# DLRM tower: where feature 10 changes from row gather to one-hot lookup, and the tensor-engine order around the third batch chunk

A Trainium2 kernel in raw Bass, reviewed for correctness before it was run.

## The reference

~~~python
import numpy as np
import jax
import jax.numpy as jnp
def _softmax(x, axis=-1):
    return jax.nn.softmax(x, axis=axis)
def _gelu(x):
    return jax.nn.gelu(x, approximate=True)
def _silu(x):
    return jax.nn.silu(x)
def _sigmoid(x):
    return jax.nn.sigmoid(x)
def _layernorm(x, axis=-1, eps=1e-05):
    m = jnp.mean(x, axis=axis, keepdims=True)
    v = jnp.var(x, axis=axis, keepdims=True)
    return (x - m) / jnp.sqrt(v + eps)
def _scatter_add(tgt, idx, src, axis=0):
    return tgt.at[idx].add(src)
def _segment_sum(src, seg, n):
    return jax.ops.segment_sum(src, seg, n)
kernel_name = 'mk_dlrm_tower_d1_rec_r8_f4bc77'
def setup_inputs(seed: int=0):
    np.random.seed(seed)
    _w = jnp.asarray
    def _rec_inputs():
        import jax
        import jax.numpy as jnp
        _tk = jax.random.key(seed)
        dense_ctx = jax.random.normal(jax.random.fold_in(_tk, 190), (512, 16), jnp.float32)
        ids = jnp.stack([jax.random.randint(jax.random.fold_in(_tk, 200 + f), (512,), 0, v, jnp.int32) for f, v in enumerate([1000, 1250, 125000, 12500, 1000, 1250, 1250, 1250, 1000, 12500, 1000, 1000, 1000, 12500, 1000, 1000, 1250, 12500, 1000, 1000, 12500, 1250, 1000, 12500, 1000, 1000, 12500])], axis=1)
        tbl_0 = 0.05 * jax.random.normal(jax.random.fold_in(_tk, 500 + 0), (1000, 128), jnp.float32)
        tbl_1 = 0.05 * jax.random.normal(jax.random.fold_in(_tk, 500 + 1), (1250, 128), jnp.float32)
        tbl_2 = 0.05 * jax.random.normal(jax.random.fold_in(_tk, 500 + 2), (125000, 128), jnp.float32)
        tbl_3 = 0.05 * jax.random.normal(jax.random.fold_in(_tk, 500 + 3), (12500, 128), jnp.float32)
        tbl_4 = 0.05 * jax.random.normal(jax.random.fold_in(_tk, 500 + 4), (1000, 128), jnp.float32)
        tbl_5 = 0.05 * jax.random.normal(jax.random.fold_in(_tk, 500 + 5), (1250, 128), jnp.float32)
        tbl_6 = 0.05 * jax.random.normal(jax.random.fold_in(_tk, 500 + 6), (1250, 128), jnp.float32)
        tbl_7 = 0.05 * jax.random.normal(jax.random.fold_in(_tk, 500 + 7), (1250, 128), jnp.float32)
        tbl_8 = 0.05 * jax.random.normal(jax.random.fold_in(_tk, 500 + 8), (1000, 128), jnp.float32)
        tbl_9 = 0.05 * jax.random.normal(jax.random.fold_in(_tk, 500 + 9), (12500, 128), jnp.float32)
        tbl_10 = 0.05 * jax.random.normal(jax.random.fold_in(_tk, 500 + 10), (1000, 128), jnp.float32)
        tbl_11 = 0.05 * jax.random.normal(jax.random.fold_in(_tk, 500 + 11), (1000, 128), jnp.float32)
        tbl_12 = 0.05 * jax.random.normal(jax.random.fold_in(_tk, 500 + 12), (1000, 128), jnp.float32)
        tbl_13 = 0.05 * jax.random.normal(jax.random.fold_in(_tk, 500 + 13), (12500, 128), jnp.float32)
        tbl_14 = 0.05 * jax.random.normal(jax.random.fold_in(_tk, 500 + 14), (1000, 128), jnp.float32)
        tbl_15 = 0.05 * jax.random.normal(jax.random.fold_in(_tk, 500 + 15), (1000, 128), jnp.float32)
        tbl_16 = 0.05 * jax.random.normal(jax.random.fold_in(_tk, 500 + 16), (1250, 128), jnp.float32)
        tbl_17 = 0.05 * jax.random.normal(jax.random.fold_in(_tk, 500 + 17), (12500, 128), jnp.float32)
        tbl_18 = 0.05 * jax.random.normal(jax.random.fold_in(_tk, 500 + 18), (1000, 128), jnp.float32)
        tbl_19 = 0.05 * jax.random.normal(jax.random.fold_in(_tk, 500 + 19), (1000, 128), jnp.float32)
        tbl_20 = 0.05 * jax.random.normal(jax.random.fold_in(_tk, 500 + 20), (12500, 128), jnp.float32)
        tbl_21 = 0.05 * jax.random.normal(jax.random.fold_in(_tk, 500 + 21), (1250, 128), jnp.float32)
        tbl_22 = 0.05 * jax.random.normal(jax.random.fold_in(_tk, 500 + 22), (1000, 128), jnp.float32)
        tbl_23 = 0.05 * jax.random.normal(jax.random.fold_in(_tk, 500 + 23), (12500, 128), jnp.float32)
        tbl_24 = 0.05 * jax.random.normal(jax.random.fold_in(_tk, 500 + 24), (1000, 128), jnp.float32)
        tbl_25 = 0.05 * jax.random.normal(jax.random.fold_in(_tk, 500 + 25), (1000, 128), jnp.float32)
        tbl_26 = 0.05 * jax.random.normal(jax.random.fold_in(_tk, 500 + 26), (12500, 128), jnp.float32)
        _rk = jax.random.fold_in(_tk, 7)
        W_top1 = 0.0521996 * jax.random.normal(jax.random.fold_in(_tk, 801), (367, 512), jnp.float32)
        W_top2 = 0.0441942 * jax.random.normal(jax.random.fold_in(_tk, 802), (512, 256), jnp.float32)
        W_top3 = 0.0625 * jax.random.normal(jax.random.fold_in(_tk, 803), (256, 1), jnp.float32)
        b_top1 = jnp.zeros((512,), jnp.float32)
        b_top2 = jnp.zeros((256,), jnp.float32)
        return (dense_ctx, ids, tbl_0, tbl_1, tbl_2, tbl_3, tbl_4, tbl_5, tbl_6, tbl_7, tbl_8, tbl_9, tbl_10, tbl_11, tbl_12, tbl_13, tbl_14, tbl_15, tbl_16, tbl_17, tbl_18, tbl_19, tbl_20, tbl_21, tbl_22, tbl_23, tbl_24, tbl_25, tbl_26, W_top1, b_top1, W_top2, b_top2, W_top3)
    dense_ctx, ids, tbl_0, tbl_1, tbl_2, tbl_3, tbl_4, tbl_5, tbl_6, tbl_7, tbl_8, tbl_9, tbl_10, tbl_11, tbl_12, tbl_13, tbl_14, tbl_15, tbl_16, tbl_17, tbl_18, tbl_19, tbl_20, tbl_21, tbl_22, tbl_23, tbl_24, tbl_25, tbl_26, W_top1, b_top1, W_top2, b_top2, W_top3 = _rec_inputs()
    def _L0_rec_setup():
        import jax, jax.numpy as jnp
        import numpy as np
        NUM_FEAS = 27
        key = jax.random.key(seed)
        inputs = jax.random.normal(key, (4096, NUM_FEAS, 128), dtype=jnp.float32)
        return {'inputs': inputs}
    _L0_rec_all = _L0_rec_setup()
    _L0_rec_in = {k: v for k, v in _L0_rec_all.items() if k in ()}
    del _L0_rec_all
    return {'dense_ctx': dense_ctx, 'ids': ids, 'tbl_0': tbl_0, 'tbl_1': tbl_1, 'tbl_2': tbl_2, 'tbl_3': tbl_3, 'tbl_4': tbl_4, 'tbl_5': tbl_5, 'tbl_6': tbl_6, 'tbl_7': tbl_7, 'tbl_8': tbl_8, 'tbl_9': tbl_9, 'tbl_10': tbl_10, 'tbl_11': tbl_11, 'tbl_12': tbl_12, 'tbl_13': tbl_13, 'tbl_14': tbl_14, 'tbl_15': tbl_15, 'tbl_16': tbl_16, 'tbl_17': tbl_17, 'tbl_18': tbl_18, 'tbl_19': tbl_19, 'tbl_20': tbl_20, 'tbl_21': tbl_21, 'tbl_22': tbl_22, 'tbl_23': tbl_23, 'tbl_24': tbl_24, 'tbl_25': tbl_25, 'tbl_26': tbl_26, 'W_top1': W_top1, 'b_top1': b_top1, 'W_top2': W_top2, 'b_top2': b_top2, 'W_top3': W_top3}
def reference(dense_ctx, ids, tbl_0, tbl_1, tbl_2, tbl_3, tbl_4, tbl_5, tbl_6, tbl_7, tbl_8, tbl_9, tbl_10, tbl_11, tbl_12, tbl_13, tbl_14, tbl_15, tbl_16, tbl_17, tbl_18, tbl_19, tbl_20, tbl_21, tbl_22, tbl_23, tbl_24, tbl_25, tbl_26, W_top1, b_top1, W_top2, b_top2, W_top3):
    import jax
    import jax.numpy as jnp
    def _L0_rec_ref(inputs):
        import jax, jax.numpy as jnp
        import numpy as np
        NUM_FEAS = 27
        n = inputs.shape[1]
        dot = jnp.einsum('bnd,bmd->bnm', inputs, inputs)
        iu, ju = jnp.triu_indices(n, k=1)
        return dot[:, iu, ju]
    e = jnp.stack([tbl_0[ids[:, 0]], tbl_1[ids[:, 1]], tbl_2[ids[:, 2]], tbl_3[ids[:, 3]], tbl_4[ids[:, 4]], tbl_5[ids[:, 5]], tbl_6[ids[:, 6]], tbl_7[ids[:, 7]], tbl_8[ids[:, 8]], tbl_9[ids[:, 9]], tbl_10[ids[:, 10]], tbl_11[ids[:, 11]], tbl_12[ids[:, 12]], tbl_13[ids[:, 13]], tbl_14[ids[:, 14]], tbl_15[ids[:, 15]], tbl_16[ids[:, 16]], tbl_17[ids[:, 17]], tbl_18[ids[:, 18]], tbl_19[ids[:, 19]], tbl_20[ids[:, 20]], tbl_21[ids[:, 21]], tbl_22[ids[:, 22]], tbl_23[ids[:, 23]], tbl_24[ids[:, 24]], tbl_25[ids[:, 25]], tbl_26[ids[:, 26]]], axis=1)
    z = _L0_rec_ref(e)
    z = z.reshape(z.shape[0], -1)
    h = jnp.concatenate([z, dense_ctx], axis=1)
    h = jnp.maximum(h @ W_top1 + b_top1, 0.0)
    h = jnp.maximum(h @ W_top2 + b_top2, 0.0)
    y = h @ W_top3
    return y
_drawn_inputs = setup_inputs
def setup_inputs(seed=0):
    import zlib
    import numpy as np
    out = dict(_drawn_inputs(seed))
    spreads = {'b_top1': (0.0, 0.1), 'b_top2': (0.0, 0.1)}
    factors = {}
    for name, (base, spread) in spreads.items():
        noise = np.random.default_rng([zlib.crc32(name.encode()), seed]).standard_normal(out[name].shape)
        drawn = base * np.exp(spread * noise) if base else spread * noise
        out[name] = jnp.asarray(drawn.astype(out[name].dtype))
    for name, factor in factors.items():
        out[name] = (out[name] * factor).astype(out[name].dtype)
    return out
~~~

## The kernel before

This version passed the check below.

~~~python
from contextlib import ExitStack
import concourse.bass as bass
from concourse import mybir
NF = 27
P = 128
ONE_HOT = (11, 12, 14, 15, 18, 19, 24, 25, 10)
FIRST_CHUNK = {10: 1}
def dlrm_tower(nc, dense_ctx, ids, tables, w_top1, b_top1, w_top2, b_top2, w_top3, out):
    fp32 = mybir.dt.float32
    fp32r = mybir.dt.float32r
    fp16 = mybir.dt.float16
    u32 = mybir.dt.uint32
    ACT = mybir.ActivationFunctionType
    ALU = mybir.AluOpType
    B, ND = dense_ctx.shape
    D = tables[0].shape[1]
    H1, H2 = w_top1.shape[1], w_top2.shape[1]
    CH = B // P
    PAD = 32
    NS = P // PAD
    NG = P // NS
    LIVE = P - PAD + NF
    STEP = 8
    NSTEP = NG // STEP
    QF = 4
    NT = len(ONE_HOT)
    FROM = [FIRST_CHUNK.get(f, 0) for f in ONE_HOT]
    GATHERED = [[f for f in range(NF) if f not in ONE_HOT or c < FIRST_CHUNK.get(f, 0)] for c in range(CH)]
    BATCHES = [[fs[i:i + QF] for i in range(0, len(fs), QF)] for fs in GATHERED]
    NB = len(BATCHES[0])
    V = tables[ONE_HOT[0]].shape[0]
    KT = 8
    VP = V // KT
    VP16 = VP // 16 * 16
    WARM = (4, 2, 2)
    RING = 8
    EARLY = 2 * NB
    NK = (NF - 1) // 2
    PITCH = NF + NK
    KC = 3
    NR = NF // KC
    NP = NR * NK
    SPARE = P - NP
    DENSE = [range(0, SPARE), range(SPARE, ND), range(ND, ND)]
    KROWS = [NP + len(r) for r in DENSE]
    O1, O2 = H1 // P, H2 // P
    def runs(features):
        found = []
        for i, f in enumerate(features):
            if found and f == found[-1][1] + found[-1][2]:
                found[-1][2] += 1
            else:
                found.append([i, f, 1])
        return found
    def pair_row(n, m):
        return n * NF - n * (n + 1) // 2 + (m - n - 1)
    def w1_pieces():
        for n in range(NF - 1):
            count = min(NK, NF - 1 - n)
            yield pair_row(n, n + 1), count, n // NR, NK * (n % NR), 1
        for m in range(NK):
            for c in range(KC):
                lo, hi = max(m + NF - NK, c * NR), min(NF, (c + 1) * NR)
                if lo < hi:
                    k = m + NF - 1 - lo
                    yield pair_row(m, lo), hi - lo, c, NK * (lo - c * NR) + k, NK - 1
        for c, r in enumerate(DENSE):
            if len(r):
                yield NF * (NF - 1) // 2 + r.start, len(r), c, NP, 1
    W1_PIECES = list(w1_pieces())
    ctx = ExitStack()
    with ctx:
        def sb(name, shape, dt=fp32):
            return ctx.enter_context(nc.sbuf_tensor(name, shape, dt))
        def ps(name, shape):
            return ctx.enter_context(nc.psum_tensor(name, shape, fp32))
        def sem(name):
            return ctx.enter_context(nc.semaphore(name))
        ids_sb = sb("ids_sb", [P, CH, NF], u32)
        rows = [sb(f"rows{i}", [P, len(GATHERED[0]), D]) for i in range(2)]
        rows_t = sb("rows_t", [D, CH, NG, NS, PAD])
        table = [sb(f"table{i}", [VP, KT, D]) for i in range(3)]
        table_hi = [sb(f"table_hi{i}", [VP, KT, D], fp32r) for i in range(3)]
        table_lo = [sb(f"table_lo{i}", [VP, KT, D], fp32r) for i in range(2)]
        one_hot = sb("one_hot", [VP, RING, B], fp32r)
        id_less_row = sb("id_less_row", [VP, NT, B], fp16)
        ids_f = sb("ids_f", [P, CH, NT])
        ids_t = sb("ids_t", [NT, B], fp16)
        pick = sb("pick", [NT, NT], fp16)
        first_row = sb("first_row", [P, 1])
        dots = sb("dots", [P, NF, NG])
        sym = sb("sym", [P, PAD, PITCH])
        pairs = sb("pairs", [P, NF, NK])
        z_t = sb("z_t", [P, CH, KC, P])
        h1 = sb("h1", [P, 2, O1, P])
        h2 = sb("h2", [P, 2, O2, P])
        y_sb = sb("y_sb", [P, CH])
        w1_sb = sb("w1_sb", [P, KC, H1])
        w2_sb = sb("w2_sb", [P, O1, H2])
        w3_sb = sb("w3_sb", [P, O2])
        b1_sb = sb("b1_sb", [P, O1])
        b2_sb = sb("b2_sb", [P, O2])
        dense_sb = sb("dense_sb", [P, CH, ND])
        dense_t = sb("dense_t", [ND, CH, P])
        ident = sb("ident", [P, P])
        nothing = sb("nothing", [P, 512], mybir.dt.bfloat16)
        ps_t = [ps(f"ps_t{i}", [P, QF, P]) for i in range(2)]
        ps_g = [ps(f"ps_g{i}", [P, STEP, P]) for i in range(2)]
        ps_rows = [ps_g[0][:, 0:4, :], ps_g[0][:, 4:8, :]]
        ps_ids = [ps_g[1][:, 0:4, :], ps_g[1][:, 4:8, :]]
        ps_act = ps("ps_act", [P, 4, P])
        ps_dve = ps("ps_dve", [P, 4, P])
        def mlp_banks(c):
            return (ps_act, ps_dve) if c < CH - 1 else (ps_g[0][:, 0:4, :], ps_g[0][:, 4:8, :])
        def ps_z(c):
            first, second = mlp_banks(c)
            return first[0:NP, 0:1, :], second[0:NP, 0:KC - 1, :]
        def ps_h(c, k, outputs):
            return mlp_banks(c)[k // (outputs // 2)][:, k % (outputs // 2), :]
        def ps_y(c):
            return mlp_banks(c)[0][:, 3, 0:1]
        Z_CHUNKS = [range(0, 1), range(1, KC)]
        Z_AT = NB - 2
        pads = rows_t[:, :, :, :, NF:PAD].rearrange("d c g s f -> d c (g s) f")
        sym_pairs = sym[:].rearrange("p n m -> p (n m)")[:, 1:1 + NF * (PITCH + 1)].rearrange(
            "p (n k) -> p n k", k=PITCH + 1)[:, :, 0:NK]
        ids_loaded = sem("ids_loaded")
        gathered = [[sem(f"gathered{i}_{q}") for q in range(NB)] for i in range(2)]
        dense_loaded = sem("dense_loaded")
        w1_loaded = sem("w1_loaded")
        w23_loaded = sem("w23_loaded")
        biases_loaded = sem("biases_loaded")
        ident_cleared = sem("ident_cleared")
        ident_ready = sem("ident_ready")
        nothing_ready = sem("nothing_ready")
        pads_ready = sem("pads_ready")
        dots_cleared = sem("dots_cleared")
        dense_transposed = sem("dense_transposed")
        dense_copied = sem("dense_copied")
        dense_placed = sem("dense_placed")
        rows_transposed = sem("rows_transposed")
        ids_converted = sem("ids_converted")
        ids_transposed = sem("ids_transposed")
        ids_t_ready = sem("ids_t_ready")
        pick_ready = sem("pick_ready")
        first_row_ready = sem("first_row_ready")
        ids_spread = sem("ids_spread")
        id_less_row_ready = sem("id_less_row_ready")
        table_loaded = [sem(f"table_loaded{i}") for i in range(3)]
        hi_ready = sem("hi_ready")
        lo_ready = sem("lo_ready")
        one_hot_ready = sem("one_hot_ready")
        one_hot_used = sem("one_hot_used")
        looked_up_copied = sem("looked_up_copied")
        products_done = sem("products_done")
        dots_by_dve = sem("dots_by_dve")
        dots_by_act = sem("dots_by_act")
        sym_blocks = sem("sym_blocks")
        pairs_ready = sem("pairs_ready")
        columns_repeated = sem("columns_repeated")
        z_transposed = sem("z_transposed")
        z_first = sem("z_first")
        z_rest = sem("z_rest")
        rows_t_copied = sem("rows_t_copied")
        layer1_done = sem("layer1_done")
        h1_first = sem("h1_first")
        h1_second = sem("h1_second")
        layer2_done = sem("layer2_done")
        h2_by_act = sem("h2_by_act")
        h2_by_dve = sem("h2_by_dve")
        layer3_done = sem("layer3_done")
        y_copied = sem("y_copied")
        out_stored = sem("out_stored")
        block = ctx.enter_context(nc.Block())
        @block.sync
        def _(sp):
            sp.dma_start(ids_sb[:], ids.rearrange("(p c) f -> p c f", c=CH)).then_inc(ids_loaded, 16)
            pieces = list(W1_PIECES)
            def load_w1(count):
                for row, count, c, p0, step in [pieces.pop(0) for _ in range(min(count, len(pieces)))]:
                    sp.dma_start(w1_sb[p0:p0 + step * (count - 1) + 1:step, c, :],
                                 w_top1[row:row + count, :]).then_inc(w1_loaded, 16)
            for t, f in enumerate(ONE_HOT):
                if t >= 3:
                    sp.wait_ge(lo_ready, t - 2)
                rows_of = tables[f].rearrange("(p k) d -> p k d", k=KT)
                sp.dma_start(table[t % 3][0:VP16], rows_of[0:VP16]).then_inc(table_loaded[t % 3], 16)
                sp.dma_start(table[t % 3][VP16:VP], rows_of[VP16:VP]).then_inc(table_loaded[t % 3], 16)
                if t == 1:
                    sp.dma_start(dense_sb[:], dense_ctx.rearrange("(p c) f -> p c f", c=CH)).then_inc(dense_loaded, 16)
                if t >= 2:
                    load_w1(6)
            load_w1(len(pieces))
            sp.dma_start(w2_sb[:], w_top2.rearrange("(p k) n -> p k n", k=O1)).then_inc(w23_loaded, 16)
            sp.dma_start(w3_sb[:], w_top3.rearrange("(p k) o -> p (k o)", k=O2)).then_inc(w23_loaded, 16)
            sp.dma_start(b1_sb[:], b_top1.rearrange("(p k) -> p k", k=O1)).then_inc(biases_loaded, 16)
            sp.dma_start(b2_sb[:], b_top2.rearrange("(p k) -> p k", k=O2)).then_inc(biases_loaded, 16)
            sp.wait_ge(dense_copied, 1)
            for k, r in enumerate(DENSE):
                if len(r):
                    sp.dma_start(z_t[NP:NP + len(r), :, k, :],
                                 dense_t[r.start:r.stop, :, :]).then_inc(dense_placed, 16)
            sp.wait_ge(y_copied, CH)
            sp.dma_start(out.rearrange("(p c) o -> p (c o)", c=CH), y_sb[:]).then_inc(out_stored, 16)
            sp.wait_ge(out_stored, 16)
        @block.gpsimd
        def _(pool):
            nc.gpsimd.memset(ident[:], 0.0).then_inc(ident_cleared, 1)
            pool.wait_ge(ident_cleared, 1)
            nc.gpsimd.affine_select(out=ident[:], in_=ident[:], compare_op=ALU.not_equal, fill=1.0, base=0,
                                    pattern=[[-1, P]], channel_multiplier=1).then_inc(ident_ready, 1)
            nc.gpsimd.iota(first_row[:], pattern=[[0, 1]], base=0, channel_multiplier=-KT,
                           allow_small_or_imprecise_dtypes=True).then_inc(first_row_ready, 1)
            nc.gpsimd.memset(pads[:, CH // 2:CH], 0.0).then_inc(pads_ready, 1)
            pool.wait_ge(ids_loaded, 16)
            for c in range(CH):
                for q, fs in enumerate(BATCHES[c]):
                    if c >= 2:
                        pool.wait_ge(rows_transposed, NB * (c - 2) + q + 1)
                    for i, f in enumerate(fs):
                        nc.gpsimd.indirect_dma_start(
                            out=rows[c % 2][:, QF * q + i, :], out_offset=None, in_=tables[f],
                            in_offset=bass.IndirectOffsetOnAxis(ap=ids_sb[:, c, f:f + 1], axis=0),
                        ).then_inc(gathered[c % 2][q], 16)
        def copy_dots(copy, c, j, s):
            q = slice(PAD * s, PAD * s + NF)
            return copy(dots[q, :, STEP * j:STEP * (j + 1)].rearrange("n m g -> n g m"),
                        ps_g[(NSTEP * c + j) % 2][q, :, NF * s:NF * (s + 1)])
        def repeat_columns(copy):
            return copy(sym[:, NF - NK:NF, NF:PITCH], sym[:, NF - NK:NF, 0:NK])
        @block.scalar
        def _(act):
            copy = nc.scalar.copy
            def copy_z(c):
                act.wait_ge(z_transposed, 2 * c + 1)
                copy(z_t[0:NP, c, 0:1, :], ps_z(c)[0]).then_inc(z_first, 1)
            def relu1(c):
                if c == 0:
                    act.wait_ge(biases_loaded, 32)
                act.wait_ge(layer1_done, O1 * c + O1 // 2)
                for k in range(0, O1 // 2):
                    last = nc.scalar.activation(h1[:, c % 2, k, :], ps_h(c, k, O1), ACT.Relu, bias=b1_sb[:, k:k + 1])
                last.then_inc(h1_first, 1)
            def relu1_second(c):
                act.wait_ge(layer1_done, O1 * (c + 1))
                for k in range(O1 // 2, O1):
                    last = nc.scalar.activation(h1[:, c % 2, k, :], ps_h(c, k, O1), ACT.Relu, bias=b1_sb[:, k:k + 1])
                last.then_inc(h1_second, 1)
            def relu2(c):
                act.wait_ge(layer2_done, 2 * c + 1)
                for k in range(0, O2 // 2):
                    last = nc.scalar.activation(h2[:, c % 2, k, :], ps_h(c, k, O2), ACT.Relu, bias=b2_sb[:, k:k + 1])
                last.then_inc(h2_by_act, 1)
            def relu2_second(c):
                act.wait_ge(layer2_done, 2 * c + 2)
                for k in range(O2 // 2, O2):
                    last = nc.scalar.activation(h2[:, c % 2, k, :], ps_h(c, k, O2), ACT.Relu, bias=b2_sb[:, k:k + 1])
                last.then_inc(h2_by_dve, 1)
            def copy_y(c):
                act.wait_ge(layer3_done, c + 1)
                copy(y_sb[:, c:c + 1], ps_y(c)).then_inc(y_copied, 1)
            def split_hi(t):
                act.wait_ge(table_loaded[t % 3], 32 * (t // 3 + 1))
                if t >= 3:
                    act.wait_ge(one_hot_used, KT * (t - 2))
                copy(table_hi[t % 3][:], table[t % 3][:]).then_inc(hi_ready, 1)
            def subtract_first_row(t):
                act.wait_ge(ids_spread, t + 1)
                nc.scalar.activation(id_less_row[:, t, P * FROM[t]:],
                                     ps_ids[t % 2][0:VP, FROM[t]:, :].rearrange("p c b -> p (c b)"),
                                     ACT.Identity, bias=first_row[0:VP, 0:1]).then_inc(id_less_row_ready, 1)
            def copy_looked_up(t):
                act.wait_ge(one_hot_used, KT * (t + 1))
                copy(rows_t[:, FROM[t]:, :, :, ONE_HOT[t]].rearrange("d c g s -> d c s g"),
                     ps_rows[t % 2][:, FROM[t]:, :].rearrange("d c (s g) -> d c s g", s=NS)).then_inc(looked_up_copied, 1)
            def copy_rows_t(b):
                c, q = divmod(b, NB)
                act.wait_ge(rows_transposed, b + 1)
                for i, f, n in runs(BATCHES[c][q]):
                    last = copy(rows_t[:, c, :, :, f:f + n].rearrange("d g s f -> d f s g"),
                                ps_t[b % 2][:, i:i + n, :].rearrange("d f (s g) -> d f s g", s=NS))
                last.then_inc(rows_t_copied, 1)
            act.wait_ge(ids_transposed, 1)
            copy(ids_t[:], ps_t[0][0:NT, :, :].rearrange("t c p -> t (c p)")).then_inc(ids_t_ready, 1)
            act.wait_ge(first_row_ready, 1)
            split_hi(0)
            subtract_first_row(0)
            subtract_first_row(1)
            split_hi(1)
            for t in range(NT):
                if t + 2 < NT:
                    subtract_first_row(t + 2)
                    split_hi(t + 2)
                copy_looked_up(t)
                if t >= 1:
                    copy_rows_t(t - 1)
            def dots_step(c, j):
                if c > 0 and j == 0:
                    act.wait_ge(sym_blocks, c)
                if (c, j) == (0, 0):
                    act.wait_ge(dots_cleared, 1)
                act.wait_ge(products_done, NSTEP * c + j + 1)
                for s in range(0, NS // 2):
                    last = copy_dots(copy, c, j, s)
                last.then_inc(dots_by_act, 1)
            for b in range(NT - 1, 2 * NB - 1):
                copy_rows_t(b)
            dots_step(0, 0)
            dots_step(0, 1)
            copy_rows_t(2 * NB - 1)
            dots_step(0, 2)
            dots_step(0, 3)
            dots_step(1, 0)
            dots_step(1, 1)
            copy_z(0)
            dots_step(1, 2)
            relu1(0)
            copy_rows_t(2 * NB)
            dots_step(1, 3)
            copy_rows_t(2 * NB + 1)
            copy_rows_t(2 * NB + 2)
            relu2(0)
            copy_rows_t(2 * NB + 3)
            copy_y(0)
            copy_rows_t(2 * NB + 4)
            copy_z(1)
            dots_step(2, 0)
            copy_rows_t(3 * NB)
            dots_step(2, 1)
            relu1(1)
            dots_step(2, 2)
            copy_rows_t(3 * NB + 1)
            dots_step(2, 3)
            copy_rows_t(3 * NB + 2)
            relu2(1)
            relu2_second(1)
            copy_rows_t(3 * NB + 3)
            copy_z(2)
            copy_rows_t(3 * NB + 4)
            copy_y(1)
            relu1(2)
            for j in range(NSTEP):
                dots_step(3, j)
            relu1_second(2)
            act.wait_ge(sym_blocks, CH)
            repeat_columns(copy).then_inc(columns_repeated, 1)
            copy_z(3)
            relu1(3)
            relu2(2)
            relu2(3)
            copy_y(2)
            copy_y(3)
        @block.vector
        def _(dve):
            copy = nc.vector.tensor_copy
            def copy_z(c):
                dve.wait_ge(z_transposed, 2 * c + 2)
                copy(z_t[0:NP, c, 1:KC, :], ps_z(c)[1]).then_inc(z_rest, 1)
            def relu1(c):
                if c == 0:
                    dve.wait_ge(biases_loaded, 32)
                dve.wait_ge(layer1_done, O1 * (c + 1))
                for k in range(O1 // 2, O1):
                    last = nc.vector.tensor_scalar(h1[:, c % 2, k, :], ps_h(c, k, O1), b1_sb[:, k:k + 1], 0.0,
                                                   ALU.add, ALU.max)
                last.then_inc(h1_second, 1)
            def relu2(c):
                dve.wait_ge(layer2_done, 2 * c + 2)
                for k in range(O2 // 2, O2):
                    last = nc.vector.tensor_scalar(h2[:, c % 2, k, :], ps_h(c, k, O2), b2_sb[:, k:k + 1], 0.0,
                                                   ALU.add, ALU.max)
                last.then_inc(h2_by_dve, 1)
            nc.vector.memset(nothing[:], 0.0).then_inc(nothing_ready, 1)
            nc.vector.memset(dots[:], 0.0).then_inc(dots_cleared, 1)
            nc.vector.memset(pads[:, 0:CH // 2], 0.0).then_inc(pads_ready, 1)
            dve.wait_ge(ident_ready, 1)
            copy(pick[:], ident[0:NT, 0:NT]).then_inc(pick_ready, 1)
            dve.wait_ge(ids_loaded, 16)
            for i, f, n in runs(ONE_HOT):
                last = copy(ids_f[:, :, i:i + n], ids_sb[:, :, f:f + n])
            last.then_inc(ids_converted, 1)
            for t in range(NT):
                dve.wait_ge(hi_ready, t + 1)
                dve.wait_ge(table_loaded[t % 3], 32 * (t // 3 + 1))
                if t >= 2:
                    dve.wait_ge(one_hot_used, KT * (t - 1))
                nc.vector.tensor_tensor(table_lo[t % 2][:], table[t % 3][:], table_hi[t % 3][:].bitcast(fp32),
                                        ALU.subtract).then_inc(lo_ready, 1)
                dve.wait_ge(id_less_row_ready, t + 1)
                for k in range(KT):
                    i = KT * t + k
                    if i >= RING:
                        dve.wait_ge(one_hot_used, i - RING + 1)
                    nc.vector.tensor_scalar(one_hot[:, i % RING, P * FROM[t]:], id_less_row[:, t, P * FROM[t]:], float(k), None,
                                            ALU.is_equal).then_inc(one_hot_ready, 1)
                if t == 1:
                    dve.wait_ge(dense_transposed, 1)
                    copy(dense_t[:], ps_dve[0:ND, :, :]).then_inc(dense_copied, 1)
            def dots_step(c, j):
                if (c, j) == (0, 0):
                    dve.wait_ge(dots_cleared, 1)
                dve.wait_ge(products_done, NSTEP * c + j + 1)
                for s in range(NS // 2, NS):
                    last = copy_dots(copy, c, j, s)
                last.then_inc(dots_by_dve, 1)
            def pick_pairs(c):
                dve.wait_ge(dots_by_dve, NSTEP * (c + 1))
                dve.wait_ge(dots_by_act, NSTEP * (c + 1))
                nc.vector.transpose(sym[:].rearrange("p n m -> p m n")[:, 0:NF, :], dots[:]).then_inc(sym_blocks, 1)
                dve.wait_ge(sym_blocks, c + 1)
                if c > 0:
                    dve.wait_ge(z_transposed, 2 * c)
                if c < CH - 1:
                    repeat_columns(copy).then_inc(columns_repeated, 1)
                copy(pairs[:, 0:NF - NK, :], sym_pairs[:, 0:NF - NK, :])
                dve.wait_ge(columns_repeated, c + 1)
                copy(pairs[:, NF - NK:NF, :], sym_pairs[:, NF - NK:NF, :]).then_inc(pairs_ready, 1)
            for j in range(NSTEP):
                dots_step(0, j)
            pick_pairs(0)
            dots_step(1, 0)
            dots_step(1, 1)
            copy_z(0)
            dots_step(1, 2)
            relu1(0)
            dots_step(1, 3)
            pick_pairs(1)
            relu2(0)
            copy_z(1)
            dots_step(2, 0)
            dots_step(2, 1)
            dots_step(2, 2)
            relu1(1)
            dots_step(2, 3)
            pick_pairs(2)
            copy_z(2)
            for j in range(NSTEP):
                dots_step(3, j)
            pick_pairs(3)
            copy_z(3)
            relu1(3)
            relu2(2)
            relu2(3)
        @block.tensor
        def _(pe):
            def spread_ids(t):
                if t >= 2:
                    pe.wait_ge(id_less_row_ready, t - 1)
                nc.tensor.matmul(ps_ids[t % 2][:, FROM[t]:, :].rearrange("p c b -> p (c b)"),
                                 pick[:, t:t + 1].to_broadcast([NT, P]), ids_t[:, P * FROM[t]:],
                                 start=True, stop=True).then_inc(ids_spread, 1)
            def look_up(t):
                pe.wait_ge(hi_ready, t + 1)
                pe.wait_ge(lo_ready, t + 1)
                if t >= 2:
                    pe.wait_ge(looked_up_copied, t - 1)
                bank = ps_rows[t % 2][:, FROM[t]:, :].rearrange("d c b -> d (c b)")
                for k in range(KT):
                    i = KT * t + k
                    pe.wait_ge(one_hot_ready, i + 1)
                    nc.tensor.matmul(bank, table_hi[t % 3][:, k, :], one_hot[:, i % RING, P * FROM[t]:],
                                     start=(k == 0), stop=False)
                    last = nc.tensor.matmul(bank, table_lo[t % 2][:, k, :], one_hot[:, i % RING, P * FROM[t]:],
                                            start=False, stop=(k == KT - 1))
                    last.then_inc(one_hot_used, 1)
            def transpose_rows(b):
                c, q = divmod(b, NB)
                pe.wait_ge(gathered[c % 2][q], 16 * sum(len(BATCHES[e][q]) for e in range(c % 2, c + 1, 2)))
                if b >= 2:
                    pe.wait_ge(rows_t_copied, b - 1)
                for i in range(len(BATCHES[c][q])):
                    last = nc.tensor.transpose(ps_t[b % 2][:, i, :], rows[c % 2][:, QF * q + i, :], ident[:])
                last.then_inc(rows_transposed, 1)
            def multiply_rows(c, j):
                if j == 0:
                    pe.wait_ge(rows_t_copied, NB * (c + 1))
                    if c == 0:
                        pe.wait_ge(looked_up_copied, NT)
                        pe.wait_ge(pads_ready, 2)
                t = NSTEP * c + j
                if t >= 2:
                    pe.wait_ge(dots_by_act, t - 1)
                    pe.wait_ge(dots_by_dve, t - 1)
                for i in range(STEP):
                    g = STEP * j + i
                    last = nc.tensor.matmul(ps_g[t % 2][0:LIVE, i, 0:NS * NF],
                                            rows_t[:, c, g, :, :].rearrange("d s f -> d (s f)")[:, 0:LIVE],
                                            rows_t[:, c, g, :, 0:NF], start=True, stop=True)
                last.then_inc(products_done, 1)
            def transpose_pairs(c):
                pe.wait_ge(pairs_ready, c + 1)
                if 0 < c < CH - 1:
                    pe.wait_ge(h2_by_act, c)
                    pe.wait_ge(h2_by_dve, c)
                    pe.wait_ge(y_copied, 1)
                for bank, ks in zip(ps_z(c), Z_CHUNKS):
                    for j, k in enumerate(ks):
                        last = nc.tensor.transpose(bank[:, j, :],
                                                   pairs[:, NR * k:NR * (k + 1), :].rearrange("p n k -> p (n k)"),
                                                   ident[:])
                    last.then_inc(z_transposed, 1)
            def layer1(c, o):
                if (c, o) == (0, 0):
                    pe.wait_ge(dense_copied, 1)
                    pe.wait_ge(dense_placed, 32)
                    pe.wait_ge(w1_loaded, 16 * len(W1_PIECES))
                for k in range(KC):
                    if o == 0 and k == 0:
                        pe.wait_ge(z_first, c + 1)
                    if o == 0 and k == 1:
                        pe.wait_ge(z_rest, c + 1)
                    K = KROWS[k]
                    last = nc.tensor.matmul(ps_h(c, o, O1), w1_sb[0:K, k, o:H1:O1], z_t[0:K, c, k, :],
                                            start=(k == 0), stop=(k == KC - 1))
                last.then_inc(layer1_done, 1)
            def layer2(c, o):
                if c == 0:
                    pe.wait_ge(w23_loaded, 32)
                pe.wait_ge(h1_first, c + 1)
                for k in range(O1):
                    if k == O1 // 2:
                        pe.wait_ge(h1_second, c + 1)
                    last = nc.tensor.matmul(ps_h(c, o, O2), w2_sb[:, k, o:H2:O2], h1[:, c % 2, k, :],
                                            start=(k == 0), stop=(k == O1 - 1))
                last.then_inc(layer2_done, 1)
            def layer3(c):
                for k in range(O2):
                    pe.wait_ge(h2_by_dve if k else h2_by_act, c + 1)
                    last = nc.tensor.matmul(ps_y(c), h2[:, c % 2, k, :], w3_sb[:, k:k + 1],
                                            start=(k == 0), stop=(k == O2 - 1))
                last.then_inc(layer3_done, 1)
            pe.wait_ge(ident_ready, 1)
            def keep_busy(count):
                for _ in range(count):
                    nc.tensor.matmul(ps_g[0][:, 0:4, :].rearrange("p c b -> p (c b)"), nothing[:, 0:P], nothing[:],
                                     start=True, stop=True)
            pe.wait_ge(nothing_ready, 1)
            keep_busy(WARM[0])
            pe.wait_ge(ids_converted, 1)
            for c in range(CH):
                last = nc.tensor.transpose(ps_t[0][0:NT, c, :], ids_f[:, c, :], ident[:])
            last.then_inc(ids_transposed, 1)
            keep_busy(WARM[1])
            pe.wait_ge(ids_t_ready, 1)
            pe.wait_ge(pick_ready, 1)
            spread_ids(0)
            spread_ids(1)
            pe.wait_ge(dense_loaded, 16)
            for c in range(CH):
                last = nc.tensor.transpose(ps_dve[0:ND, c, :], dense_sb[:, c, :], ident[:])
            last.then_inc(dense_transposed, 1)
            keep_busy(WARM[2])
            for t in range(NT):
                look_up(t)
                if t + 2 < NT:
                    spread_ids(t + 2)
                if t >= 1:
                    transpose_rows(t - 1)
            for b in range(NT - 1, 2 * NB - 1):
                transpose_rows(b)
            multiply_rows(0, 0)
            multiply_rows(0, 1)
            transpose_rows(2 * NB - 1)
            multiply_rows(0, 2)
            multiply_rows(0, 3)
            multiply_rows(1, 0)
            multiply_rows(1, 1)
            transpose_pairs(0)
            multiply_rows(1, 2)
            layer1(0, 0)
            layer1(0, 1)
            transpose_rows(2 * NB)
            layer1(0, 2)
            layer1(0, 3)
            multiply_rows(1, 3)
            transpose_rows(2 * NB + 1)
            transpose_rows(2 * NB + 2)
            layer2(0, 0)
            layer2(0, 1)
            transpose_rows(2 * NB + 3)
            layer3(0)
            transpose_rows(2 * NB + 4)
            transpose_pairs(1)
            multiply_rows(2, 0)
            transpose_rows(3 * NB)
            multiply_rows(2, 1)
            layer1(1, 0)
            layer1(1, 1)
            multiply_rows(2, 2)
            layer1(1, 2)
            layer1(1, 3)
            transpose_rows(3 * NB + 1)
            multiply_rows(2, 3)
            transpose_rows(3 * NB + 2)
            layer2(1, 0)
            layer2(1, 1)
            transpose_rows(3 * NB + 3)
            transpose_pairs(2)
            layer1(2, 0)
            layer1(2, 1)
            transpose_rows(3 * NB + 4)
            layer3(1)
            for j in range(NSTEP):
                multiply_rows(3, j)
            layer1(2, 2)
            layer1(2, 3)
            layer2(2, 0)
            transpose_pairs(3)
            layer1(3, 0)
            layer1(3, 1)
            layer1(3, 2)
            layer1(3, 3)
            layer2(2, 1)
            layer2(3, 0)
            layer2(3, 1)
            layer3(2)
            layer3(3)
def kernel(**inputs):
    import numpy as np
    import concourse.bacc as bacc
    from concourse.bass_utils import run_bass_kernel_spmd
    nc = bacc.Bacc("TRN2", target_bir_lowering=False, num_devices=1)
    arrays, aps = {}, {}
    for name, value in inputs.items():
        a = np.ascontiguousarray(value)
        arrays[f"in_{name}"] = a.view(np.uint32) if name == "ids" else a
        aps[name] = nc.dram_tensor(f"in_{name}", a.shape, mybir.dt.from_np(arrays[f"in_{name}"].dtype),
                                   kind="ExternalInput").ap()
    out = nc.dram_tensor("out", (inputs["dense_ctx"].shape[0], 1), mybir.dt.float32, kind="ExternalOutput").ap()
    dlrm_tower(nc, aps["dense_ctx"], aps["ids"], [aps[f"tbl_{f}"] for f in range(NF)],
               aps["W_top1"], aps["b_top1"], aps["W_top2"], aps["b_top2"], aps["W_top3"], out)
    return run_bass_kernel_spmd(nc, [arrays], core_ids=[0]).results[0]["out"]
~~~

## The change

Feature 10 is now gathered by indirect DMA for the first two batch chunks, and its one-hot matmul lookup covers only chunks 2 and 3. This trims the lookup matmuls, compares and copies from 384 columns to 256 and uses the free slot in the fifth of chunk 1's gather batches. On the tensor engine, one first-layer output of chunk 2 moves behind the last row transpose and `layer3(1)`. ScalarE can then start the final `copy_rows_t` sooner, while the matmul fills the time before `multiply_rows(3, 0)` can run.

~~~diff
--- before.py
+++ after.py
@@ -3,9 +3,9 @@
 from concourse import mybir
 NF = 27
 P = 128
 ONE_HOT = (11, 12, 14, 15, 18, 19, 24, 25, 10)
-FIRST_CHUNK = {10: 1}
+FIRST_CHUNK = {10: 2}
 def dlrm_tower(nc, dense_ctx, ids, tables, w_top1, b_top1, w_top2, b_top2, w_top3, out):
     fp32 = mybir.dt.float32
     fp32r = mybir.dt.float32r
     fp16 = mybir.dt.float16
@@ -596,11 +596,11 @@
             layer2(1, 1)
             transpose_rows(3 * NB + 3)
             transpose_pairs(2)
             layer1(2, 0)
-            layer1(2, 1)
             transpose_rows(3 * NB + 4)
             layer3(1)
+            layer1(2, 1)
             for j in range(NSTEP):
                 multiply_rows(3, j)
             layer1(2, 2)
             layer1(2, 3)
~~~

## The check

The check is the build for the chip, then a run in the instruction-level simulator with its race detector on. The run must end, and the outputs must be finite and agree with the reference within bounds. The ways it can end:

A. it passes
B. a data race: two accesses to the same memory (SBUF, PSUM or DRAM) that nothing orders, a PSUM bank conflict among them
C. a semaphore race: a wait that different increments can meet, or an increment or clear that is not ordered with a wait and can change what the wait sees
D. deadlock or hang: instructions wait on each other for ever, whether the build finds the cycle, the simulator stops, or the run times out
E. NaN or inf turns up in an output or on the way
F. wrong values: finite, but they differ from the reference by more than the check allows
G. a read of memory that was never written or still holds another tile's data, or an access out of bounds
H. the build refuses the kernel: no space, an operand or instruction that the hardware rules do not allow, or a check of the builder such as low-precision accumulation
I. the chip stops the program with an error

## The review, before the run

**PSUM bank `ps_act` around chunk 2 (highest risk).** `ps_act` is `[P, 4, P]` fp32, which is 2 KiB per partition and exactly one bank. For c < 3 it holds `ps_z` first (slot 0), `ps_h` outputs 0 and 1 of layer 1 (slots 0 and 1), output 0 of layer 2 (slot 0), and `ps_y` (slot 3, column 0).

The new PE order is `transpose_pairs(2)`, `layer1(2, 0)`, `transpose_rows(19)`, `layer3(1)`, `layer1(2, 1)`, `multiply_rows(3, j)`. `layer3(1)` writes `ps_act[:, 3, 0:1]` and raises `layer3_done` to 2. That releases `copy_y(1)` on ScalarE, which reads that column on all 128 partitions.

PE's next instructions are the three matmuls of `layer1(2, 1)` into `ps_act[:, 1, :]`, in the same bank and the same four quadrants. `layer1` waits on `z_first` and `z_rest` only when `o == 0`, so with `o == 1` there is no wait at all. Nothing makes PE wait for `y_copied` to reach 2.

The neighbouring guards do not close this:
- `pe.wait_ge(y_copied, 1)` in `transpose_pairs(2)` covers only chunk 0's y and runs before `layer3(1)`.
- `relu1(2)` waits for `layer1_done` 10, but it follows `copy_y(1)` on ScalarE, so it orders nothing earlier.

Before the change, PE's next write to `ps_act` after `layer3(1)` was `layer2(2, 0)`. It waits `h1_first >= 3`, which `relu1(2)` raises after `copy_y(1)`, so the bank was safe.

Timing does not separate the two accesses. After `transpose_rows(19)`, ScalarE makes two short copies (features 23 and 26) and then `copy_y(1)`. Meanwhile PE runs two one-column matmuls and then three 128-column fp32 matmuls. The windows probably overlap.

The addresses are disjoint, but the Trainium skill, page "PSUM — Partial Sum Buffer", says a TensorE write and a ScalarE read collide per bank and quadrant, whatever the columns. The existing `y_copied` guard for chunk 0 protects the same kind of disjoint-column pair.

**Gather counts.** `GATHERED` has 19, 19, 18, 18 features, so there are five batches per chunk and `NB` stays 5. Chunk 1 waits for 64, 64, 64, 64, 48. Chunk 3's last batch waits for 16·(3+2) = 80. The sum over `BATCHES[e][q]` computes exactly these. Safe.

**`rows` reuse.** Nineteen slots are allocated and chunk 1 uses slots 0 to 18. Chunk 3's gathers wait `rows_transposed >= NB * (c - 2) + q + 1`. Safe.

**Coverage of `rows_t`.** Feature 10 of chunks 0 and 1 comes from `copy_rows_t`. Chunks 2 and 3 come from `copy_looked_up(8)` with `FROM` 2. `multiply_rows` waits for 5(c+1) row copies and, once, all nine lookups. Safe.

**Lookup slices at t = 8.** `spread_ids`, `subtract_first_row`, the `one_hot` write and read, the bank slice and the final copy all start at chunk 2 or column 256. No unwritten column is read, and ranks match the earlier 384-column form. Safe.

**Other banks.** `ps_t` is guarded by `rows_t_copied >= b - 1`. For the row products `ps_g` is guarded by both dots semaphores, and `ps_dve` by `z_rest`, `h1_second` and `h2_by_dve`. Safe.

**Accumulation.** `layer1(2, 0)`, `layer3(1)` and `layer1(2, 1)` are complete groups in sequence, so a `start` that clears the bank's written bits harms no open group.

**Deadlock.** ScalarE order is `copy_rows_t(19)`, `copy_y(1)`, `relu1(2)`, which matches the new PE order. `layer1_done` still reaches 10 and 12. No cycle.

**Numerics.** Chunk 1's feature 10 becomes a plain gather, which is at least as exact as before.

Least trust: `layer3(1)` directly followed by `layer1(2, 1)`, against `copy_y(1)`.

A 14%, B 79%, C 1%, D 1%, E 1%, F 1%, G 1%, H 1%, I 1%.

Forecast: B.

## The result

The version failed with a data race.

~~~text
PsumBankConflict: PSUM bank conflict (core 0): Activation READ(ps_act) and the earlier PE WRITE(ps_act) both use PSUM bank 6, partitions 0-31, and nothing orders them: the earlier instruction is PE instruction #398 and engine Activation is only synchronized with PE instructions through #395. Two engines may not access one 2048-byte PSUM bank within the same 32-partition quadrant at the same time, reads included and whether or not their bytes overlap (here partitions 0-127 on PE and 0-127 on Activation): the bank is one single-ported RAM per partition and the hardware does not arbitrate. On trn2 the NEFF runs to completion and NRT reports TRAINIUM_NC_ERROR_TYPE_PSUM_COLLISION (NRT_EXEC_COMPLETED_WITH_ERR, code 1004), a colliding read can return corrupted data and a colliding Activation or DVE write is mostly dropped; measured for every pairing of a PE write, an Activation read or write and a DVE read or write in one block, clean across quadrants and across banks. Order the two with a semaphore wait, or put them on different banks. (neuron-cc's scheduler fences such pairs, in a pass concourse does not run; Tile serializes the accesses to each PSUM bank.)
Prior Instruction I-1495 :  PE Matmult out=[dt.float32@ps_act_set+128:[[512, 128], [1, 128]]] in=[dt.float32@z_t_set+1024:[[1536, 117], [1, 128]], dt.float32@w1_sb_set+1025:[[1536, 117], [4, 128]]] start_tensor_calc=False stop_tensor_calc=True tile_size=(128, 128) tile_position=(0, 0)  update:S[layer1_done]++1
Current Instruction I-555 : ACT TensorCopy wait:S[layer3_done]>=2 out=[dt.float32@y_sb_set+1:[[4, 128], [1, 1]]] in=[dt.float32@ps_act_set+384:[[512, 128], [1, 1]]]  update:S[y_copied]++1
~~~

## The repair

A later version passed the same check. Against the failing version:

~~~diff
--- before.py
+++ after.py
@@ -598,8 +598,8 @@
             transpose_pairs(2)
             layer1(2, 0)
             transpose_rows(3 * NB + 4)
+            layer1(2, 1)
             layer3(1)
-            layer1(2, 1)
             for j in range(NSTEP):
                 multiply_rows(3, j)
             layer1(2, 2)
~~~

## Why

The fault is the order of two calls, `layer3(1)` and `layer1(2, 1)`, in the tensor-engine block. The version before the change ran `layer1(2, 1)` ahead of `transpose_rows(3 * NB + 4)` and `layer3(1)`. The change put it directly behind `layer3(1)`.

For chunks 0 to 2, `mlp_banks` returns `(ps_act, ps_dve)`. `ps_y(1)` is therefore `ps_act[:, 3, 0:1]`, and `ps_h(2, 1, O1)` is `ps_act[:, 1, :]`. `ps_act` holds 4 × 128 fp32 values per partition, which is 2048 bytes and one whole bank. The columns are disjoint, but the bank and all four quadrants are the same.

The events run as follows.

1. The last matmul of `layer3(1)` raises `layer3_done` to 2.
2. That satisfies the wait in `copy_y(1)`, which then reads `ps_act` column 384. This is the current instruction in the message: `wait:S[layer3_done]>=2`, `ps_act_set+384`, output `y_sb_set+1`.
3. PE goes on to the three matmuls of `layer1(2, 1)`. `layer1` waits on `z_first` and `z_rest` only under `o == 0`, so these three have no wait. No wait on PE in the new order asks for `y_copied` to reach 2.

The operand offsets identify the prior instruction. `z_t` has 384 elements per chunk, so +1024 is 2·384 + 2·128: chunk 2, k = 2. `w1_sb` has 512 per k, so +1025 is k = 2, o = 1. Output +128 is slot 1. It is the third matmul of `layer1(2, 1)`.

The message says ScalarE is synchronized with PE through #395 and the writer is #398. The gap of three matches the three matmuls that follow the end of `layer3(1)`.

The repair moves `layer1(2, 1)` in front of `layer3(1)` again, while leaving it behind `transpose_rows(3 * NB + 4)`. Its writes now precede the instruction that raises `layer3_done`, so the existing wait in `copy_y(1)` covers them.

After `layer3(1)`, the next PE work outside `ps_g` is `layer1(2, 2)` and `layer1(2, 3)`, whose outputs lie in `ps_dve`. PE's next write to `ps_act` is `layer2(2, 0)`, which waits `h1_first` at 3. `relu1(2)` raises that after `copy_y(1)` in ScalarE's own order. The conflict is therefore cured by order, not hidden.

Two parts of the change survive in the passing version and so did not cause the failure: `FIRST_CHUNK = {10: 2}`, and the move of `layer1(2, 1)` past the last row transpose. A `pe.wait_ge(y_copied, 2)` before `layer1(2, 1)` should also order the pair (not run).

The evidence does not show whether the two accesses overlapped in simulated time; the message speaks of missing order. It also says nothing about the speed of either order.

## On a chip

It could do harm on a chip: the Trainium skill, page "PSUM — Partial Sum Buffer", reports that a TensorE write and a ScalarE read of one bank and quadrant, even at disjoint columns, raise `PSUM_COLLISION`, end the run with status 1004 and can corrupt the read. Here the corrupted read would be chunk 1's column of `y_sb`. That rests on the page and the tool message; no chip run is shown, and harm needs the two accesses to meet in time.

## The review in hindsight

The review was right, and named the exact pair that the tool reported. The deciding step was asking what holds PE back after `layer3(1)`: "`layer1` waits on `z_first` and `z_rest` only when `o == 0`, so with `o == 1` there is no wait at all." It then closed off the nearby guards, `y_copied` at 1 and `relu1(2)`, one by one.

It also compared with the old order, where the next `ps_act` write was `layer2(2, 0)` behind `h1_first`. That explained why the earlier version was safe without any explicit wait for `copy_y(1)`, and the same chain protects the repaired version.

Its remark that "The windows probably overlap" is an estimate that no run shows. The conclusion did not need it, since the reported fault is that nothing orders the two accesses.

Its findings that the feature 10 gathers and lookup slices were safe are borne out: that part is unchanged in the version that passed.

## What to carry to other kernels

When a call is moved within one engine's program, list the PSUM banks it writes and find each other engine's access that the new position can now run beside. Of the producer engine's own instructions, a wait on its semaphore can cover only those issued up to the increment; a write moved behind the increment loses that protection without any semaphore line changing. Compare by bank and 32-partition quadrant, not by column, because the Trainium skill, page "PSUM — Partial Sum Buffer", counts accesses at the same time to disjoint columns of one bank and quadrant as a collision. Check also that waits under a condition such as `o == 0` still cover the call that was moved.
